# A change to a kernel

A Trainium2 kernel in raw Bass. Each change is traced through the code before it is run; then its result is given, and at the end why.

## The inputs

From the reference program:

~~~python
kernel_name = 'mk_seq_postln_d1_jaxref_r4_17ef04'
~~~

The reference program's inputs, by name, type and shape:

~~~text
L0_attn_x: float32 [32, 512, 256]
L0_attn_Wk: float32 [256, 256]
L0_attn_Wv: float32 [256, 256]
L0_attn_Wr: float32 [256, 256]
L0_attn_Wo: float32 [256, 256]
L0_attn_spatial_decay: float32 [256]
L0_attn_spatial_first: float32 [256]
L0_attn_mix_k: float32 [256]
L0_attn_mix_v: float32 [256]
L0_attn_mix_r: float32 [256]
L0_ffn_attention_mask: float32 [4, 1, 1024, 1024]
L0_ffn_position_ids: int32 [4, 1024]
L0_ffn_router_w: float32 [256, 1]
L0_ffn_router_b: float32 [1]
L0_ffn_wq: float32 [256, 256]
L0_ffn_wk: float32 [256, 256]
L0_ffn_wv: float32 [256, 256]
L0_ffn_wo: float32 [256, 256]
L0_ffn_w1: float32 [256, 1024]
L0_ffn_w2: float32 [1024, 256]
L0_ffn_ln1: float32 [256]
L0_ffn_ln2: float32 [256]
~~~

## The kernel

This version passes the check below. Parts that the changes do not touch are left out, as marked.

~~~python
import concourse.bass as bass
from concourse import mybir
from contextlib import ExitStack
import numpy as np
def rwkv_then_selected_block_kernel(nc, x_tok, x_chan, w_attn, columns, mask_rows, positions,
                                    router_w, router_b, w_qk, w_v, w_o, w_up, w_down,
                                    out):
    fp32 = mybir.dt.float32
    i32 = mybir.dt.int32
    u32 = mybir.dt.uint32
    ALU = mybir.AluOpType
    ACT = mybir.ActivationFunctionType
    AX = mybir.AxisListType
    P = 128
    B, T, C = x_tok.shape
    CC = C // P
    TJ = T // P
    HALF = C // 4
    EPS = 1e-5
    RING = 4
    DEN_EXP = 32
    LN2 = 0.6931471805599453
    K = T // 8
    KC = K - 1
    NP = B // 2
# ... lines 26 to 38 left out
    with ctx:
        def sb(name, shape, dt=fp32):
            return ctx.enter_context(nc.sbuf_tensor(name, shape, dt))
        def sem(name):
            return ctx.enter_context(nc.semaphore(name))
# ... lines 44 to 49 left out
        ident = sb("ident", [P, P])
        cols = sb("cols", [P, 4 * CC + 3])
        uw = cols[:, 0:2 * CC].rearrange("p (a c) -> p a c", c=CC)
        gains = cols[:, 2 * CC:4 * CC].rearrange("p (a c) -> p a c", c=CC)
# ... lines 54 to 56 left out
        rwb = sb("rwb", [P, C])
# ... lines 58 to 62 left out
        lnbias = sb("lnbias", [P, 2])
        MEAN, VAR, DOT, VE, VN, S1, S2 = range(7)
        stats_all = sb("stats_all", [P, B, TJ, 7])
        weights = sb("weights", [P, TJ * B])
        tokval = sb("tokval", [P, B, TJ, 2])
        ptok = sb("ptok", [P, MB, TJ], i32)
        ARENA = 34000
        arena = sb("arena", [P, ARENA])
        top = [0]
        def place(*shape):
            n = 1
            for s in shape:
                n *= s
            a = arena[:, top[0]:top[0] + n]
            top[0] += n
            assert top[0] <= ARENA, top[0]
            if len(shape) == 2:
                a = a.rearrange("p (a b) -> p a b", b=shape[1])
            elif len(shape) == 3:
                a = a.rearrange("p (a b c) -> p a b c", b=shape[1], c=shape[2])
            return a
        def both(*shape):
            return [place(*shape), place(*shape)]
# ... lines 86 to 92 stand in the diff
        ab = both(2 * CC, T)
        aa = [x[:, 0:CC, :] for x in ab]
        bb = [x[:, CC:2 * CC, :] for x in ab]
        ld = both(CC, T)
        gg = both(CC, T)
        junk = place(TJ, C)
        diff = place(T)
        st6 = both(TJ, 6)
        stat = both(TJ, 7)
        nm = both(TJ)
        ps = ctx.enter_context(nc.psum_tensor("ps", [P, 8, 512], fp32))
        psK, psR, psV = ps[:, 0:2, :], ps[:, 2:4, :], ps[:, 4:6, :]
        psY = ps[:, 6:8, :].rearrange("p a (j c) -> p (a j) c", c=C)
        wseq = [sb("wseq0", [B, T]), sb("wseq1", [B, T])]
        topv = sb("topv", [B, K])
        topi = sb("topi", [B, K], u32)
        topf = sb("topf", [B, K])
        ones = sb("ones", [B, P])
        slots4 = sb("slots4", [B, 4, K])
        bcol = sb("bcol", [P, 3])
        bcol_i = sb("bcol_i", [P, 1], i32)
        sel = sb("sel", [P, 4, NP])
        row_i = sb("row_i", [P, NP], i32)
        msk_i = sb("msk_i", [P, NP], i32)
        slotval = sb("slotval", [P, NP, 2])
# ... lines 118 to 120 left out
        trg = sb("trg", [P, 2, NP, HD // 2])
        blk = sb("blk", [P, P // HD])
        bm = sb("bm", [P, 2])
# ... lines 124 to 130 stand in the diff
        xsel = place(NP, C)
        x1 = place(NP, C)
        mall = place(NP, K)
        after_mall = top[0]
        ib = place(NP, 2 * K)
        oh = place(NP, TJ, P)
        mrow = [place(T) for _ in range(RING)]
# ... lines 138 to 146 stand in the diff
        rtmp = place(2 * C)
        qT = both(CC, P)
        kblk = [place(CC, 2 * P) for _ in range(2)]
        sc = place(H, K)
        mx = both(H)
        pT = both(H // 2, P)
# ... lines 153 to 169 stand in the diff
        edges_zero = sem("edges_zero")
        ident_made = sem("ident_made")
        consts_made = sem("consts_made")
# ... lines 173 to 194 left out
        y_added = sem("y_added")
# ... lines 196 to 203 left out
        values_kept = sem("values_kept")
# ... lines 205 to 225 left out
        x_made = sem("x_made")
# ... lines 227 to 232 left out
        mall_done = sem("mall_done")
# ... lines 234 to 240 left out
        rope_done = sem("rope_done")
# ... lines 242 to 254 left out
        o_done = sem("o_done")
        o_turned = sem("o_turned")
        oT_done = sem("oT_done")
# ... lines 258 to 263 stand in the diff
        h2T_done = sem("h2T_done")
        up_ready = sem("up_ready")
        gelu_done = sem("gelu_done")
# ... lines 267 to 270 left out
        fbn_done = sem("fbn_done")
        fag_done = sem("fag_done")
        fvar_done = sem("fvar_done")
# ... lines 274 to 280 stand in the diff
        out_v = out.rearrange("b (p j) c -> b p j c", j=TJ)
        out_rows = out.rearrange("b t c -> (b t) c")
        def rstd_of(tile, at):
            return tile[:, at.n:at.n + 1] if isinstance(at.n, int) else tile[:, bass.ts(at.n, 1)]
# ... lines 285 to 292 stand in the diff
            for k in range(RING):
                period(At(0, k))
            with eng.Fori(1, B // RING) as i:
                for k in range(RING):
                    period(At(i, k))
            for k in range(DEPTH):
                period(At(B // RING, k))
        class At:
            def __init__(self, i, k, ring=RING):
                self.i, self.k, self.ring = i + k // ring, k % ring, ring
                self.n = self.i * ring + self.k
                self.par, self.turn = self.k % 2, self.i * (ring // 2) + self.k // 2
            def back(self, d):
                return At(self.i, self.k - d, self.ring)
            def exists(self):
                return not isinstance(self.n, int) or 0 <= self.n < B
            def below(self, count):
                return not isinstance(self.n, int) or self.n < count
            def is_pair(self, back):
                return not isinstance(self.n, int) or 0 <= self.n - back < NP
            def had(self, d):
                return not isinstance(self.n, int) or self.n >= d
        def pairs(eng, period):
            for k in range(RING):
                period(At(0, k))
# ... lines 318 to 324 stand in the diff
                step(At(0, k, 2))
            with eng.Fori(1, count // 2 - 1) as i:
                for k in range(2):
# ... lines 328 to 330 left out
        def ahead(eng, period):
            for k in range(RING):
                period(At(0, k))
            with eng.Fori(1, NP // RING - 1) as i:
# ... lines 335 to 338 left out
        def plain(eng, step):
            for k in range(RING):
                step(At(0, k))
            with eng.Fori(1, NP // RING) as i:
                for k in range(RING):
                    step(At(i, k))
        @block.sync
        def _(sp):
            sp.dma_start(cols[:, :], columns).then_inc(small_in, 16)
            sp.dma_start(rwb[:, :], router_w.rearrange("(a c) -> a c", a=1).to_broadcast([P, C])).then_inc(small_in, 16)
            sp.dma_start(ptok[:, :, :], positions.rearrange("(b t) a -> b (t a)", b=MB)[:, 0:T].rearrange("b (p j) -> p b j", j=TJ)).then_inc(pos_in, 16)
            sp.dma_start(rbb[:, :], router_b.rearrange("(a c) -> a c", a=1).to_broadcast([P, 1])).then_inc(small_in, 16)
            def load_channels(s):
                if s.had(RING):
                    sp.wait_ge(r_ready, s.n - (RING - 1))
                else:
                    sp.wait_ge(edges_zero, 2 * RING)
                sp.dma_start(xs[s.k][0:HALF, 1:T], x_chan[s.n, 0:HALF, 0:T - 1]).then_inc(chan_in[s.k], 16)
# ... lines 357 to 370 stand in the diff
            for k in range(RING):
                period(At(0, k))
            for dst, src in ((wqk, w_qk), (wv, w_v), (wo, w_o), (wup, w_up), (wdn, w_down)):
                sp.dma_start(dst[:, :, :], src.rearrange("(c p) o -> p c o", p=P)).then_inc(w2_in, 16)
# ... lines 375 to 381 stand in the diff
            g = nc.gpsimd
            g.memset(ident[:, :], 0.0).then_inc(ident_made, 1)
            pool.wait_ge(ident_made, 1)
            g.affine_select(out=ident[:, :], in_=ident[:, :], compare_op=ALU.not_equal, fill=1.0,
# ... lines 386 to 389 left out
            g.memset(lnbias[:, 0:1], -DEN_EXP * LN2).then_inc(consts_made, 1)
            g.memset(lnbias[:, 1:2], 1e-6).then_inc(consts_made, 1)
# ... lines 392 to 403 left out
            def wait_apart(semaphore, value):
                pool.wait_ge(semaphore, value)
                if not isinstance(value, int):
                    g.tensor_tensor(tick[:, :], mhalf[:, 0:1], phalf[:, 0:1], ALU.add)
# ... lines 408 to 421 left out
            def log_sum_of(s):
                pool.wait_ge(ls_done, s.n + 1)
                g.tensor_tensor(ld[s.par][:, :, :], ld[s.par][:, :, :], er[s.par][:, :, :], ALU.add).then_inc(sum_done, 1)
            def scale_of(s):
# ... lines 426 to 428 left out
                g.tensor_tensor(stat[s.par][:, :, S1:S2 + 1], stat[s.par][:, :, VE:VN + 1], mhalf[:, 0:2 * TJ].rearrange("p (j a) -> p j a", a=2), ALU.pow).then_inc(s2_done, 1)
            differences_of(At(0, 0))
            mixes_of(At(0, 0))
            def period(at):
                nxt = at.back(-1)
                if nxt.exists():
                    differences_of(nxt)
                if nxt.exists():
                    mixes_of(nxt)
                if at.had(1) and at.back(1).exists():
                    log_sum_of(at.back(1))
                if at.had(3) and at.back(3).exists():
# ... lines 441 to 443 left out
            with pool.Fori(1, B // RING - 1) as i:
                for k in range(RING):
                    period(At(i, k))
            for k in range(RING + DEPTH):
                period(At(B // RING - 1, k))
            def store_group(n):
                pool.wait_ge(outr_done, n + 1)
                for q in range(GP * n, GP * (n + 1)):
                    g.indirect_dma_start(out_rows, bass.IndirectOffsetOnAxis(ap=row_i[:, q:q + 1], axis=0),
                                         outr[:, q, :], None).then_inc(scattered, 16)
# ... lines 454 to 467 stand in the diff
                if g_ >= 1:
                    store_group(g_ - 1)
            store_group(NG - 1)
            pool.wait_ge(scattered, 16 * NP)
        @block.tensor
        def _(pe):
            mm = nc.tensor.matmul
            def projections(s):
                pe.wait_ge(mixed, s.n + 1)
                for m, ps, ready, used in ((0, psK, k_ready, ek_done), (1, psV, v_ready, ekv_done), (2, psR, r_ready, er_done)):
                    if s.had(1):
                        pe.wait_ge(used, s.n)
                    for o in range(CC):
                        for c in range(CC):
                            rhs = xm[s.par][:, m, :] if c == 0 else xc[s.k][:, c, :]
                            last = mm(ps[:, o, :], wa[:, m, c, o * P:(o + 1) * P], rhs, start=(c == 0), stop=(c == CC - 1))
                    last.then_inc(ready, 1)
            def outputs(s):
                pe.wait_ge(g_ready, s.n + 1)
                if s.had(1):
                    pe.wait_ge(y_added, s.n)
                for j in range(TJ):
                    for c in range(CC):
                        last = mm(psY[:, j, :], gg[s.par][:, c, j * P:(j + 1) * P], wa[:, 3, c, :], start=(c == 0), stop=(c == CC - 1))
                last.then_inc(y_ready, 1)
            def period(at):
                if at.exists():
                    projections(at)
                if at.had(2) and at.back(2).exists():
# ... lines 497 to 502 left out
            pe.wait_ge(y_added, B)
            for j in range(TJ):
                last = nc.tensor.transpose(ps[0:B, 7, j * P:(j + 1) * P], weights[:, j * B:(j + 1) * B], ident[:, :])
            last.then_inc(w_turned, 1)
            def slots_turn(i):
                for h in range(2):
                    last = mm(ps[h * K:(h + 1) * K, 5 + i // 2, i * NP:(i + 1) * NP], slots4[:, i, :], ident[0:B, h:B:2], start=True, stop=True)
# ... lines 510 to 513 left out
            for i in range(4):
                pe.wait_ge(spread_made, i + 1)
                mm(ps[:, i, :], ones[:, :], spread[0:B, i, :], start=True, stop=True).then_inc(ib_ready, 1)
            pe.wait_ge(slots_ready, 1)
            slots_turn(2)
            slots_turn(3).then_inc(slots_turned, 1)
            def pick_values(at):
# ... lines 521 to 531 stand in the diff
                if at.had(2):
                    pe.wait_ge(mt_copied, at.n - 1)
                for j in range(TJ):
                    last = nc.tensor.transpose(ps[:, at.par, j * P:(j + 1) * P],
                                               mrow[at.k].rearrange("p (q j) -> p j q", j=TJ)[:, j, :], ident[:, :])
                last.then_inc(mt_turned, 1)
            def mask_pick(at):
                pe.wait_ge(mt_copied, at.n + 1)
                if at.had(2):
                    pe.wait_ge(mall_done, at.n - 1)
                for j in range(TJ):
                    last = mm(ps[:, 2 + at.par, 0:P], mrt[at.par][:, j, :], oh[:, at.n, j, :], start=(j == 0), stop=(j == TJ - 1))
# ... lines 544 to 548 left out
            def mask_period(at):
                if at.back(-1).below(NP):
# ... lines 551 to 553 left out
            def project_qk(at):
                pe.wait_ge(hnT_done, at.n + 1)
                if at.had(1):
                    pe.wait_ge(rope_done, at.n)
                for c in range(CC):
                    last = mm(ps[:, 7, :], hnT[at.par][:, c, :], wqk[:, c, :], start=(c == 0), stop=(c == CC - 1))
# ... lines 560 to 573 left out
            def o_turn(at):
                pe.wait_ge(o_done, at.n + 1)
                if at.had(1):
                    pe.wait_ge(x1_done, at.n)
# ... lines 578 to 580 left out
            def hn_turn(at):
# ... lines 582 to 585 left out
                for c in range(CC):
                    last = nc.tensor.transpose(ps[:, 5, c * P:(c + 1) * P], hn[at.par][:, c * P:(c + 1) * P], ident[:, :])
                last.then_inc(hn_turned, 1)
            def scores(at):
# ... lines 590 to 593 left out
                for b in range(2):
                    for c in range(CC):
                        for t in range(4):
                            rows = slice(32 * t, 32 * t + 32)
                            keys = kblk[at.par][rows, c, :].rearrange("p (h k) -> p h k", h=2)
                            last = mm(ps[b * K:(b + 1) * K, t, c * P:(c + 1) * P].rearrange("p (h k) -> p h k", h=2),
                                      qT[at.par][rows, c, b * K:(b + 1) * K], keys[:, :, b * K:(b + 1) * K], start=True, stop=True)
                last.then_inc(scores_ready, 1)
            def qk_turn(at, hn_before):
                pe.wait_ge(rope_done, at.n + 1)
                pe.wait_ge(hnT_done, hn_before)
                for c in range(4):
                    last = nc.tensor.transpose(ps[:, 5, c * P:(c + 1) * P], rq[at.par][:, c * P:(c + 1) * P], ident[:, :])
                last.then_inc(qk_turned, 1)
            def values(at, v_before):
                pe.wait_ge(pT_done, at.n + 1)
                pe.wait_ge(vblk_done, v_before)
                for b in range(2):
                    for hp in range(H // 2):
                        last = mm(ps[b * K:(b + 1) * K, 4, hp * 34:(hp + 1) * 34], pT[at.par][:, hp % 4 * CC + hp // 4, b * K:(b + 1) * K],
                                  vblk[at.k][:, b, hp * 34:(hp + 1) * 34], start=True, stop=True)
                last.then_inc(pv_ready, 1)
            def project_o(at):
                pe.wait_ge(oT_done, at.n + 1)
# ... lines 618 to 623 stand in the diff
                if at.is_pair(2):
                    p_turn(at.back(2))
                if at.below(NP):
                    project_v(at)
                if at.is_pair(3):
                    o_turn(at.back(3))
                if at.back(-1).below(NP):
                    hn_turn(at.back(-1))
                if at.is_pair(1):
# ... lines 633 to 653 stand in the diff
                    if g.had(1):
                        pe.wait_ge(gelu_done, FC // 2 * (g.n - 1) + k + 1)
                    for h in range(2):
                        f = 2 * k + h
                        for c in range(CC):
                            last = mm(ps[:, k, h * GP * P:(h + 1) * GP * P], wup[:, c, f * P:(f + 1) * P],
                                      h2T[:, c, bass.ts(g.n, GP * P)], start=(c == 0), stop=(c == CC - 1))
                    last.then_inc(up_ready, 1)
            def down(g):
# ... lines 663 to 665 left out
                for i in range(GP):
                    for f in range(FC):
                        last = mm(ps[:, 4 + g.par, i * C:(i + 1) * C], uT[g.par][:, f, i * P:(i + 1) * P], wdn[:, f, :],
                                  start=(f == 0), stop=(f == FC - 1))
                last.then_inc(dn_ready, 1)
            def mlp_period(g):
                if g.back(-1).below(NG):
# ... lines 673 to 676 left out
        @block.scalar
        def _(act):
# ... lines 679 to 681 left out
            a.activation(euw[:, :, :], uw, ACT.Exp, scale=1.0 / T).then_inc(eu_made, 1)
            act.wait_ge(consts_made, 5)
            def exp_k_of(s):
# ... lines 685 to 687 left out
                a.activation(ek[s.par][:, :, :], psK[:, :, :], ACT.Exp).then_inc(ek_done, 1)
            def exp_r_of(s):
# ... lines 690 to 692 left out
                a.activation(er[s.par][:, :, :], psR[:, :, :], ACT.Exp, scale=-1.0).then_inc(er_done, 1)
            def ln_den_of(s):
# ... lines 695 to 697 left out
                a.activation(ld[s.par][:, :, :], bb[s.par][:, :, :], ACT.Ln, scale=2.0 ** -DEN_EXP).then_inc(ld_done, 1)
            def ln_gate_of(s):
                act.wait_ge(clamp_done, s.n + 1)
                a.activation(er[s.par][:, :, :], er[s.par][:, :, :], ACT.Ln, bias=1.0).then_inc(ls_done, 1)
            def reciprocal_of(s):
                act.wait_ge(sum_done, s.n + 1)
                a.activation(ld[s.par][:, :, :], ld[s.par][:, :, :], ACT.Exp, scale=-1.0, bias=lnbias[:, 0:1]).then_inc(rec_done, 1)
# ... lines 705 to 715 stand in the diff
                if at.had(1) and at.back(1).exists():
                    reciprocal_of(at.back(1))
                if at.exists():
# ... lines 719 to 721 left out
                if at.had(3) and at.back(3).exists():
# ... lines 723 to 725 left out
            for i in range(4):
                act.wait_ge(ib_ready, i + 1)
                a.activation(ib[:, 4 * i:4 * i + 4, :].rearrange("p n k -> p (n k)"), ps[:, i, :], ACT.Copy).then_inc(ib_copied, 1)
# ... lines 729 to 731 left out
            def mask_copy(at):
# ... lines 733 to 735 left out
                a.activation(mrt[at.par].rearrange("p c k -> p (c k)"), ps[:, at.par, :], ACT.Copy).then_inc(mt_copied, 1)
            def square_of(at):
                act.wait_ge(x_made, at.n + 1)
                if at.had(2):
                    act.wait_ge(ssq_done, at.n - 1)
                a.activation(squares[at.par], xsel[:, at.n, :], ACT.Square, accum_out=rstd_of(ssq, at)).then_inc(ssq_done, 1)
# ... lines 742 to 744 left out
            plain(act, slot_period)
            act.wait_ge(ssq_done, NP)
            a.activation(rstd[:, :], ssq[:, :], ACT.Ln, scale=1.0 / C, bias=lnbias[:, 1:2]).then_inc(rstd_done, 1)
            act.wait_ge(rstd_done, 1)
            a.activation(rstd[:, :], rstd[:, :], ACT.Exp, scale=-0.5).then_inc(rstd_done, 1)
# ... lines 750 to 756 left out
            def v_copy(at):
# ... lines 758 to 760 left out
                for b in range(2):
                    for h in range(2):
                        dst = vblk[at.k][h * K:(h + 1) * K, b, :].rearrange("p (n d) -> p n d", d=34)[:, :, h * HD:(h + 1) * HD]
                        src = ps[b * K:(b + 1) * K, 4, 0:C].rearrange("p (n d) -> p n d", d=2 * HD)[:, :, h * HD:(h + 1) * HD]
                        last = a.activation(dst, src, ACT.Copy)
                last.then_inc(vblk_done, 1)
            def exp_p(at):
# ... lines 768 to 770 left out
                a.activation(pr[at.par][:, :, 0:KC], sc[:, :, 0:KC], ACT.Exp).then_inc(exp_done, 1)
            def q_copy(at):
# ... lines 773 to 775 left out
                a.activation(qT[at.par].rearrange("p c k -> p (c k)"), ps[:, 5, 0:CC * P], ACT.Copy).then_inc(qT_done, 1)
            def k_copy(at):
                for h in range(2):
                    last = a.activation(kblk[at.par][:, :, h * P:(h + 1) * P], ps[:, 5, CC * P:2 * CC * P].rearrange("p (c k) -> p c k", c=CC),
                                        ACT.Copy, scale=bm[:, h:h + 1])
                last.then_inc(kblk_done, 1)
            def pT_copy(at):
# ... lines 783 to 785 left out
                a.activation(pT[at.par].rearrange("p n k -> p (n k)"), ps[:, 0:2, :].rearrange("p b k -> p (b k)"), ACT.Copy).then_inc(pT_done, 1)
            def oT_copy(at):
                act.wait_ge(o_turned, at.n + 1)
# ... lines 789 to 795 stand in the diff
                    v_copy(at)
                if at.is_pair(3):
                    oT_copy(at.back(3))
                if at.back(-1).below(NP):
                    hnT_copy(at.back(-1))
# ... lines 801 to 823 stand in the diff
                for k in range(FC // 2):
                    act.wait_ge(up_ready, FC // 2 * g.n + k + 1)
                    a.activation(uT[g.par][:, 2 * k:2 * k + 2, :].rearrange("p f n -> p (f n)"), ps[:, k, :], ACT.Gelu_apprx_tanh).then_inc(gelu_done, 1)
            by_twos(act, NG, gelu_of)
        @block.vector
        def _(dve):
# ... lines 830 to 838 left out
            v.tensor_scalar(bcol[:, 1:2], bcol[:, 0:1], float(T), None, ALU.mult)
            v.tensor_scalar(bcol[:, 2:3], bcol[:, 0:1], float(MB - 1), 2048.0, ALU.min, ALU.mult)
            for j in range(TJ):
                v.tensor_scalar(tcol[:, j:j + 1], bcol[:, 0:1], float(TJ), float(j), ALU.mult, ALU.add)
            dve.wait_ge(pos_in, 16)
            v.tensor_copy(tokval[:, 0:MB, :, 1], ptok[:, :, :])
            v.tensor_copy(tokval[:, MB:B, :, 1], ptok[:, MB - 1, :].unsqueeze(1).to_broadcast([P, B - MB, TJ])).then_inc(b_made, 1)
# ... lines 846 to 848 left out
            v.reduce_sum(bm[:, :], blk[:, :].rearrange("p (n h) -> p h n", h=2), AX.X).then_inc(bm_made, 1)
            for c in range(CC):
                v.tensor_scalar(ewb[:, c, :], ewb[:, c, :], euw[:, 1, c:c + 1], None, ALU.mult).then_inc(ewb_made, 1)
            v.bn_stats(rwst[:, 0:6], rwb[:, :]).then_inc(rw_chain, 1)
# ... lines 853 to 855 left out
            v.tensor_scalar(rwb[:, :], rwb[:, :], rwst[:, 6:7], None, ALU.subtract).then_inc(rw_chain, 1)
            dve.wait_ge(rw_chain, 3)
            dve.wait_ge(ewb_made, 1 + CC)
            def recurrence_of(s):
# ... lines 860 to 862 left out
                v.tensor_tensor(ekv[:, :, :], ek[par][:, :, :], psV[:, :, :], ALU.mult).then_inc(ekv_done, 1)
# ... lines 864 to 867 left out
                for c in range(CC):
                    v.tensor_tensor_scan(bb[par][:, c, 1:T], ewb[:, c, 0:T - 1], ek[par][:, c, 0:T - 1], 0.0, ALU.mult, ALU.add)
                dve.wait_ge(ekv_done, s.n + 1)
                for c in range(CC):
                    last = v.tensor_tensor_scan(aa[par][:, c, 1:T], ewb[:, c, 0:T - 1], ekv[:, c, 0:T - 1], 0.0, ALU.mult, ALU.add)
                last.then_inc(scan_done, 1)
                dve.wait_ge(scan_done, s.n + 1)
                for c in range(CC):
                    last = v.scalar_tensor_tensor(bb[par][:, c, :], ek[par][:, c, :], euw[:, 0, c:c + 1], bb[par][:, c, :], ALU.mult, ALU.add)
                last.then_inc(den_done, 1)
                for c in range(CC):
                    last = v.scalar_tensor_tensor(aa[par][:, c, :], ekv[:, c, :], euw[:, 0, c:c + 1], aa[par][:, c, :], ALU.mult, ALU.add)
# ... lines 880 to 883 left out
            def gate_of(s):
# ... lines 885 to 889 left out
                for c in range(CC):
                    last = v.tensor_tensor(gg[par][:, c, :].rearrange("p (j q) -> p q j", j=TJ),
                                           aa[par][:, c, :].rearrange("p (q j) -> p q j", j=TJ),
                                           ld[par][:, c, :].rearrange("p (q j) -> p q j", j=TJ), ALU.mult)
                last.then_inc(g_ready, 1)
# ... lines 895 to 910 stand in the diff
                last.then_inc(aggr_done, 1)
                dve.wait_ge(aggr_done, s.n + 1)
                v.tensor_scalar(stat[par][:, :, VE], stat[par][:, :, VAR], EPS, None, ALU.add)
                v.tensor_scalar(stat[par][:, :, VN], stat[par][:, :, VAR], 1.0 + EPS / 4, EPS * EPS / 4, ALU.mult, ALU.add).then_inc(t2_done, 1)
            def shift_of(s):
                dve.wait_ge(s2_done, s.n + 1)
                v.scalar_tensor_tensor(nm[s.par][:, :], stat[s.par][:, :, MEAN], -1.0, stat[s.par][:, :, S2], ALU.mult, ALU.mult).then_inc(nm_done, 1)
                v.tensor_copy(stats_all[:, s.n, :, :], stat[s.par][:, :, :]).then_inc(stats_kept, 1)
            def period(at):
                if at.exists():
                    recurrence_of(at)
                if at.exists():
                    clamp_of(at)
                if at.had(1) and at.back(1).exists():
                    gate_of(at.back(1))
                if at.had(3) and at.back(3).exists():
                    shift_of(at.back(3))
                if at.had(2) and at.back(2).exists():
# ... lines 929 to 931 left out
            def link(ins):
                n_chain[0] += 1
                ins.then_inc(dve_chain, 1)
                dve.wait_ge(dve_chain, n_chain[0])
            dve.wait_ge(stats_kept, B)
            link(v.tensor_tensor(weights[:, :].rearrange("p (j b) -> p b j", j=TJ), stats_all[:, :, :, DOT], stats_all[:, :, :, S1], ALU.mult))
            v.tensor_scalar(weights[:, :], weights[:, :], rbb[:, 0:1], None, ALU.add).then_inc(w_ready, 1)
            link(v.tensor_tensor(tokval[:, :, :, 0], stats_all[:, :, :, VN], stats_all[:, :, :, S2], ALU.mult))
            link(v.tensor_tensor(tokval[:, :, :, 0], tokval[:, :, :, 0], stats_all[:, :, :, S1], ALU.mult))
            dve.wait_ge(w_turned, 1)
            link(v.tensor_copy(wseq[0][:, :].rearrange("b (p j) -> b j p", j=TJ), ps[0:B, 7, :].rearrange("b (j p) -> b j p", j=TJ)))
            for r in range(K // 8):
                eight = slice(8 * r, 8 * r + 8)
                link(v.max(topv[:, eight], wseq[r % 2][:, :]))
                link(v.max_index(topi[:, eight], topv[:, eight], wseq[r % 2][:, :]))
                if r < K // 8 - 1:
                    link(v.match_replace(wseq[1 - r % 2][:, :], topv[:, eight], wseq[r % 2][:, :], NEG))
            link(v.tensor_copy(topf[:, :], topi[:, :]))
            v.tensor_scalar(slots4[:, 0, :], topf[:, :], bcol[0:B, 1:2], None, ALU.add)
            v.tensor_scalar(slots4[:, 1, :], topf[:, :], 2.0, bcol[0:B, 2:3], ALU.mult, ALU.add).then_inc(idx_listed, 1)
            for i in range(4):
                v.tensor_tensor(spread[0:B, i, :].rearrange("b (n k) -> b n k", k=K), topf[:, :].unsqueeze(1).to_broadcast([B, B // 4, K]),
                                ident[0:B, i * B // 4:(i + 1) * B // 4].unsqueeze(2).to_broadcast([B, B // 4, K]), ALU.mult).then_inc(spread_made, 1)
            dve.wait_ge(idx_turned, 1)
            v.tensor_copy(row_i[:, :], ps[:, 5, 0:NP]).then_inc(idx_ready, 1)
            v.tensor_copy(msk_i[:, :], ps[:, 5, NP:2 * NP]).then_inc(idx_ready, 1)
            link(v.tensor_scalar(slots4[:, 3, :], topv[:, :], topv[:, K - 1:K], -1.0, ALU.is_gt, ALU.mult))
            v.tensor_scalar(slots4[:, 3, :], slots4[:, 3, :], 2.0, None, ALU.add)
            v.tensor_copy(slots4[:, 2, 0:KC], topv[:, 0:KC])
            v.memset(slots4[:, 2, KC:K], 0.0).then_inc(slots_ready, 1)
# ... lines 962 to 964 left out
            for par in range(2):
                v.memset(pr[par][:, :, KC:K], 0.0).then_inc(zeros_made, 1)
            dve.wait_ge(zeros_made, RING + 2)
            for k in range(RING):
                for h in range(2):
                    v.memset(vblk[k][h * K:(h + 1) * K, :, :].rearrange("p b (n d) -> p (b n) d", d=34)[:, :, 32 + h:33 + h], 1.0).then_inc(zeros_made, 1)
            dve.wait_ge(slots_turned, 1)
            v.tensor_copy(sel[:, 2:4, :].rearrange("p a n -> p (a n)"), ps[:, 6, 2 * NP:4 * NP]).then_inc(sel_made, 1)
            dve.wait_ge(sel_made, 1)
            def one_hot(at):
                v.tensor_tensor(oh[:, at.n, :, :], ib[:, at.n, :].unsqueeze(1).to_broadcast([P, TJ, P]),
# ... lines 976 to 984 stand in the diff
                if at.back(-2).below(NP):
                    one_hot(at.back(-2))
                keep_values(at)
# ... lines 988 to 993 left out
            dve.wait_ge(values_kept, NP)
            dve.wait_ge(inv_made, HD // 2)
            HF = HD // 2
            link(v.tensor_tensor(ang[:, :].rearrange("p (n d) -> p n d", d=HF), slotval[:, :, 1].unsqueeze(2).to_broadcast([P, NP, HF]),
                                 inv[:, :].unsqueeze(1).to_broadcast([P, NP, HF]), ALU.mult))
            v.tensor_scalar(trn[:, 0, :], ang[:, :], TWO_PI_INV, 0.25, ALU.mult, ALU.add)
            link(v.tensor_scalar(trn[:, 1, :], ang[:, :], TWO_PI_INV, None, ALU.mult))
            link(v.tensor_scalar(trn[:, :, :], trn[:, :, :], MAGIC, MAGIC, ALU.add, ALU.subtract))
            trf = trg[:, :, :, :].rearrange("p a n d -> p a (n d)")
            twice = ang[:, :].unsqueeze(1).to_broadcast([P, 2, NP * HF])
            link(v.scalar_tensor_tensor(trf, trn[:, :, :], -C1, twice, ALU.mult, ALU.add))
            link(v.scalar_tensor_tensor(trf, trn[:, :, :], -C2, trf, ALU.mult, ALU.add))
            link(v.scalar_tensor_tensor(trf, trn[:, :, :], -C3, trf, ALU.mult, ALU.add))
            link(v.tensor_scalar(trf[:, 0, :], trf[:, 0, :], HALF_PI, None, ALU.add))
            v.tensor_scalar(trn[:, :, :], trf, PI, -PI, ALU.min, ALU.max).then_inc(ang_ready, 1)
            def mask_keep(at):
                dve.wait_ge(mm_done, at.n + 1)
                for b in range(2):
                    block = slice(b * K, (b + 1) * K)
                    last = v.tensor_copy(mall[block, at.n, :], ps[block, 2 + at.par, block])
                last.then_inc(mall_done, 1)
# ... lines 1015 to 1018 left out
            plain(dve, slot_period)
            mask_keep(At(NP // RING, -1))
            dve.wait_ge(rstd_done, 2)
            dve.wait_ge(mall_done, NP)
            dve.wait_ge(sin_done, 1)
            def normed(at):
                if at.had(2):
                    dve.wait_ge(hn_turned, at.n - 1)
                v.tensor_scalar(hn[at.par], xsel[:, at.n, :], rstd_of(rstd, at), None, ALU.mult).then_inc(hn_made, 1)
            def softmax_in(at):
                dve.wait_ge(scores_ready, at.n + 1)
                if at.had(1):
                    dve.wait_ge(exp_done, at.n)
                mask = mall[:, at.n, :].unsqueeze(1).unsqueeze(1).to_broadcast([P, 4, 4, K])
                v.tensor_tensor(sc.rearrange("p (t h) k -> p t h k", t=4), ps[:, 0:4, 0:256].rearrange("p t (h k) -> p t h k", k=K),
                                mask, ALU.add).then_inc(s_done, 1)
                dve.wait_ge(s_done, at.n + 1)
                v.tensor_reduce(mx[at.par], sc[:, :, 0:KC], AX.X, ALU.max).then_inc(mx_done, 1)
                dve.wait_ge(mx_done, at.n + 1)
                v.tensor_tensor(sc[:, :, 0:KC], sc[:, :, 0:KC], mx[at.par].unsqueeze(2).to_broadcast([P, H, KC]),
                                ALU.subtract).then_inc(sub_done, 1)
            def rope(at):
# ... lines 1041 to 1046 left out
                cos = trg[:, 0, at.n, :].unsqueeze(1)
                sin = trg[:, 1, at.n, :].unsqueeze(1)
                v.tensor_tensor(dst, src, cos.unsqueeze(1).to_broadcast([P, 2 * H, 2, HF]), ALU.mult)
                for half in range(2):
                    last = v.tensor_tensor(tmp[:, :, half, :], src[:, :, 1 - half, :], sin.to_broadcast([P, 2 * H, HF]), ALU.mult)
                last.then_inc(rope_part, 1)
                dve.wait_ge(rope_part, at.n + 1)
                for half, op in ((0, ALU.subtract), (1, ALU.add)):
                    last = v.tensor_tensor(dst[:, :, half, :], dst[:, :, half, :], tmp[:, :, half, :], op)
                last.then_inc(rope_done, 1)
            def output_of(at):
# ... lines 1058 to 1063 left out
                v.tensor_tensor(osb[at.par].rearrange("p (n h d) -> p n h d", h=2, d=HD), o[:, :, 0:32].rearrange("p n (h d) -> p n h d", h=2),
                                rd[at.par].rearrange("p (n h) -> p n h", h=2).unsqueeze(3).to_broadcast([P, H // 2, 2, HD]),
                                ALU.mult).then_inc(o_done, 1)
            def residual(at):
                dve.wait_ge(wo_ready, at.n + 1)
                v.tensor_tensor(x1[:, at.n, :], ps[:, 6, 0:C], xsel[:, at.n, :], ALU.add).then_inc(x1_done, 1)
            def att_period(at):
                if at.below(NP):
                    rope(at)
                if at.back(-2).below(NP):
                    normed(at.back(-2))
                if at.is_pair(1):
                    softmax_in(at.back(1))
                if at.is_pair(2):
                    output_of(at.back(2))
                if at.is_pair(3):
                    residual(at.back(3))
# ... lines 1081 to 1096 stand in the diff
                v.tensor_tensor(x2g, ps[:, 4 + g.par, :].rearrange("p (i c) -> p i c", c=C), x1[:, pair0, :], ALU.add).then_inc(x2_read, 1)
                dve.wait_ge(x2_read, g.n + 1)
                v.tensor_tensor(x2g, x2g, sel[:, 2, pair0].unsqueeze(2).to_broadcast([P, GP, C]), ALU.mult).then_inc(x2_weighted, 1)
                dve.wait_ge(x2_weighted, g.n + 1)
                v.tensor_tensor(x2g, x2g, xshare[:, pair0, :], ALU.add).then_inc(x2_done, 1)
                dve.wait_ge(x2_done, g.n + 1)
                for i in range(GP):
                    last = v.bn_stats(f[:, i, 0:6], x2g[:, i, :])
# ... lines 1105 to 1111 left out
                v.tensor_scalar(f[:, :, 8], f[:, :, 7], EPS, None, ALU.add).then_inc(fvar_done, 1)
                dve.wait_ge(fpow_done, g.n + 1)
                for i in range(GP):
                    last = v.tensor_scalar(outr[:, pair_at(g, i), :].rearrange("p a c -> p (a c)"), x2g[:, i, :],
                                           f[:, i, 6:7], f[:, i, 9:10], ALU.subtract, ALU.mult)
# ... lines 1117 to 1147 left out
~~~

## The check

Each version is built for the chip and then run in the instruction-level simulator with its race detector on. The run must end, and the outputs must be finite and agree with the reference within bounds. A version can fail by a data race, a semaphore race, a deadlock, NaN or inf, wrong values, a read of memory that it has not written, or a refusal by the build. The simulator fills memory that was never written with NaN and refuses most reads of bytes that still belong to an earlier tile.

## Change 1, to the kernel above

~~~diff
--- before.py
+++ after.py
@@ -86,7 +86,7 @@
         xs = [place(T) for _ in range(4)]
         xc = [place(CC, T) for _ in range(4)]
         xm = both(3, T)
-        xt = both(TJ, C)
+        xt = [place(TJ, C) for _ in range(RING)]
         ek = both(CC, T)
         er = both(CC, T)
         ekv = place(CC, T)
@@ -124,7 +124,7 @@
         tcol = sb("tcol", [P, TJ])
         ssq = sb("ssq", [P, NP])
         rstd = sb("rstd", [P, NP])
-        rstd2 = sb("rstd2", [P, NP])
+        norm2 = [sb("norm2_0", [P, 3]), sb("norm2_1", [P, 3])]
         fst = sb("fst", [P, 2, GP, 10])
         dtick = sb("dtick", [P, 1])
         top[0] = 0
@@ -138,9 +138,16 @@
         mrt = both(TJ, P)
         squares = both(C)
         spread = place(4, 512)
+        assert top[0] <= ARENA - 4224
+        top[0] = ARENA - 4224
         pr = both(H, K)
         vblk = [place(2, H // 2 * 34) for _ in range(RING)]
         top[0] = after_mall
+        h2T = place(CC, NP * P)
+        hn2 = both(C)
+        squares2 = both(C)
+        xshare = place(NP, C)
+        after_shares = top[0]
         hn = both(C)
         hnT = both(CC, P)
         rq = both(2 * C)
@@ -153,17 +160,14 @@
         rd = both(H)
         osb = both(C)
         oT = both(CC, P)
-        top[0] = after_mall
-        h2T = place(CC, NP * P)
+        assert top[0] <= ARENA - 4224
+        top[0] = after_shares
         uT = both(FC, GP * P)
-        hn2 = both(C)
         x2 = both(GP, C)
         outr = place(NP, C)
-        sq2 = outr
-        xshare = place(NP, C)
         chan_in = [sem(f"chan_in{p}") for p in range(4)]
-        tok_in = [sem(f"tok_in{p}") for p in range(2)]
-        row_out = [sem(f"row_out{p}") for p in range(2)]
+        tok_in = [sem(f"tok_in{p}") for p in range(4)]
+        row_out = [sem(f"row_out{p}") for p in range(4)]
         w_in = sem("w_in")
         w2_in = sem("w2_in")
         small_in = sem("small_in")
@@ -258,6 +262,7 @@
         wo_ready = sem("wo_ready")
         x1_done = sem("x1_done")
         ssq2_done = sem("ssq2_done")
+        ln2_done = sem("ln2_done")
         rstd2_done = sem("rstd2_done")
         hn2_made = sem("hn2_made")
         hn2_turned = sem("hn2_turned")
@@ -274,7 +279,8 @@
         fpow_done = sem("fpow_done")
         outr_done = sem("outr_done")
         scattered = sem("scattered")
-        rows_in = [sem(f"rows_in{k}") for k in range(RING)]
+        rows_in = sem("rows_in")
+        shares_made = sem("shares_made")
         mrow_in = [sem(f"mrow_in{k}") for k in range(4)]
         chan_v = x_chan.rearrange("b (c p) t -> b p c t", p=P)
         tok_v = x_tok.rearrange("b (p j) c -> b p j c", j=TJ)
@@ -285,8 +291,8 @@
         def pair_at(g, i):
             return slice(GP * g.n + i, GP * g.n + i + 1) if isinstance(g.n, int) else bass.ds(g.n * GP + i, 1)
         def first_part_over(eng):
-            for par in range(2):
-                eng.wait_ge(row_out[par], 16 * (B // 2))
+            for k in range(RING):
+                eng.wait_ge(row_out[k], 16 * (B // RING))
         block = ctx.enter_context(nc.Block())
         DEPTH = 3
         def periods(eng, period):
@@ -318,7 +324,7 @@
             with eng.Fori(1, NP // RING - 1) as i:
                 for k in range(RING):
                     period(At(i, k))
-            for k in range(RING + 3):
+            for k in range(RING + 4):
                 period(At(NP // RING - 1, k))
         def by_twos(eng, count, step):
             for k in range(2):
@@ -357,14 +363,14 @@
                 sp.dma_start(xs[s.k][HALF:P, 0:T - 1], x_chan[s.n, HALF:P, 1:T]).then_inc(chan_in[s.k], 16)
                 sp.dma_start(xc[s.k][:, :, :], chan_v[s.n]).then_inc(chan_in[s.k], 16)
             def load_tokens(s):
-                if s.had(2):
-                    sp.wait_ge(row_out[s.par], 16 * s.turn)
-                sp.dma_start(xt[s.par][:, :, :], tok_v[s.n]).then_inc(tok_in[s.par], 16)
+                if s.had(RING):
+                    sp.wait_ge(row_out[s.k], 16 * s.i)
+                sp.dma_start(xt[s.k][:, :, :], tok_v[s.n]).then_inc(tok_in[s.k], 16)
             def period(at):
                 if at.back(-2).exists():
                     load_channels(at.back(-2))
-                if at.had(1):
-                    load_tokens(at.back(1))
+                if at.exists():
+                    load_tokens(at)
             load_channels(At(0, 0))
             sp.dma_start(wa[:, :, :, :], w_attn.rearrange("m (c p) o -> p m c o", p=P)).then_inc(w_in, 16)
             load_channels(At(0, 1))
@@ -375,7 +381,7 @@
             with sp.Fori(1, B // RING - 1) as i:
                 for k in range(RING):
                     period(At(i, k))
-            for k in range(RING + 1):
+            for k in range(RING):
                 period(At(B // RING - 1, k))
         @block.gpsimd
         def _(pool):
@@ -454,14 +460,16 @@
             pool.wait_ge(idx_ready, 2)
             first_part_over(pool)
             for q in range(NP):
-                if q >= RING:
-                    pool.wait_ge(x_made, q - RING + 1)
                 g.indirect_dma_start(xsel[:, q, :], None, out_rows,
-                                     bass.IndirectOffsetOnAxis(ap=row_i[:, q:q + 1], axis=0)).then_inc(rows_in[q % RING], 16)
+                                     bass.IndirectOffsetOnAxis(ap=row_i[:, q:q + 1], axis=0)).then_inc(rows_in, 16)
+            for q in range(NP):
                 if q >= RING:
                     pool.wait_ge(mt_turned, q - RING + 1)
                 g.indirect_dma_start(mrow[q % RING], None, mask_rows,
                                      bass.IndirectOffsetOnAxis(ap=msk_i[:, q:q + 1], axis=0)).then_inc(mrow_in[q % RING], 16)
+            pool.wait_ge(x_made, NP)
+            pool.wait_ge(mall_done, NP)
+            g.tensor_tensor(xshare, xsel, sel[:, 3, :].unsqueeze(2).to_broadcast([P, NP, C]), ALU.mult).then_inc(shares_made, 1)
             for g_ in range(NG):
                 pool.wait_ge(fvar_done, g_ + 1)
                 g.tensor_tensor(fst[:, g_ % 2, :, 9], fst[:, g_ % 2, :, 8], mhalf[:, 0:GP], ALU.pow).then_inc(fpow_done, 1)
@@ -521,11 +529,9 @@
                 pe.wait_ge(oh_made, at.n + 1)
                 if at.had(2):
                     pe.wait_ge(values_kept, at.n - 1)
-                for b in range(2):
-                    for j in range(TJ):
-                        seq = 2 * at.n + b
-                        last = mm(ps[b * K:(b + 1) * K, 6 + at.par, 0:2], oh[:, at.n, j, b * K:(b + 1) * K], tokval[:, seq, j, :],
-                                  start=(j == 0), stop=(j == TJ - 1))
+                for j in range(TJ):
+                    last = mm(ps[:, 6 + at.par, 0:4], oh[:, at.n, j, :], tokval[:, 2 * at.n:2 * at.n + 2, j, :],
+                              start=(j == 0), stop=(j == TJ - 1))
                 last.then_inc(values_picked, 1)
             def mask_turn(at):
                 pe.wait_ge(mrow_in[at.k], 16 * (at.i + 1))
@@ -618,6 +624,12 @@
                 for c in range(CC):
                     last = mm(ps[:, 6, 0:C], oT[at.par][:, c, :], wo[:, c, :], start=(c == 0), stop=(c == CC - 1))
                 last.then_inc(wo_ready, 1)
+            def hn2_turn(at, q_before):
+                pe.wait_ge(hn2_made, at.n + 1)
+                pe.wait_ge(rope_done, q_before)
+                for c in range(CC):
+                    last = nc.tensor.transpose(ps[:, 7, c * P:(c + 1) * P], hn2[at.par][:, c * P:(c + 1) * P], ident[:, :])
+                last.then_inc(hn2_turned, 1)
             def att_period(at):
                 if at.below(NP):
                     project_qk(at)
@@ -633,21 +645,17 @@
                     scores(at.back(1))
                 if at.below(NP):
                     qk_turn(at, at.n + 2 if at.back(-1).below(NP) else NP)
+                if at.is_pair(4):
+                    hn2_turn(at.back(4), at.n + 1 if at.below(NP) else NP)
                 if at.is_pair(2):
                     values(at.back(2), at.n + 1 if at.below(NP) else NP)
+                if at.is_pair(4):
+                    pe.wait_ge(h2T_done, at.back(4).n + 1)
                 if at.is_pair(3):
                     project_o(at.back(3))
             pe.wait_ge(w2_in, 5 * 16)
             hn_turn(At(0, 0))
             pairs(pe, att_period)
-            def hn2_turn(at):
-                pe.wait_ge(hn2_made, at.n + 1)
-                if at.had(2):
-                    pe.wait_ge(h2T_done, at.n - 1)
-                for c in range(CC):
-                    last = nc.tensor.transpose(ps[:, 6 + at.par, c * P:(c + 1) * P], hn2[at.par][:, c * P:(c + 1) * P], ident[:, :])
-                last.then_inc(hn2_turned, 1)
-            plain(pe, hn2_turn)
             def up(g):
                 pe.wait_ge(h2T_done, GP * (g.n + 1))
                 for k in range(FC // 2):
@@ -705,11 +713,11 @@
             def rows_of(s):
                 act.wait_ge(nm_done, s.n + 1)
                 for j in range(TJ):
-                    last = a.activation(xt[s.par][:, j, :], xt[s.par][:, j, :], ACT.Identity,
+                    last = a.activation(xt[s.k][:, j, :], xt[s.k][:, j, :], ACT.Identity,
                                         scale=stat[s.par][:, j, S2:S2 + 1], bias=nm[s.par][:, j:j + 1])
                 last.then_inc(rows_done, 1)
                 act.wait_ge(rows_done, s.n + 1)
-                act.dma_start(out_v[s.n], xt[s.par][:, :, :]).then_inc(row_out[s.par], 16)
+                act.dma_start(out_v[s.n], xt[s.k][:, :, :]).then_inc(row_out[s.k], 16)
             def period(at):
                 if at.exists():
                     exp_k_of(at)
@@ -789,7 +797,22 @@
                 if at.had(2):
                     act.wait_ge(wo_ready, at.n - 1)
                 a.activation(oT[at.par].rearrange("p c k -> p (c k)"), ps[:, 6, 0:C], ACT.Copy).then_inc(oT_done, 1)
+            def norm2_of(at):
+                act.wait_ge(x1_done, at.n + 1)
+                a.activation(squares2[at.par], x1[:, at.n, :], ACT.Square, accum_out=norm2[at.par][:, 0:1]).then_inc(ssq2_done, 1)
+                act.wait_ge(ssq2_done, at.n + 1)
+                a.activation(norm2[at.par][:, 1:2], norm2[at.par][:, 0:1], ACT.Ln, scale=1.0 / C, bias=lnbias[:, 1:2]).then_inc(ln2_done, 1)
+                act.wait_ge(ln2_done, at.n + 1)
+                a.activation(norm2[at.par][:, 2:3], norm2[at.par][:, 1:2], ACT.Exp, scale=-0.5).then_inc(rstd2_done, 1)
+                a.activation(hn2[at.par], x1[:, at.n, :], ACT.Copy, scale=norm2[at.par][:, 2:3]).then_inc(hn2_made, 1)
+            def h2T_copy(at):
+                act.wait_ge(hn2_turned, at.n + 1)
+                for c in range(CC):
+                    last = a.activation(h2T[:, c, bass.ts(at.n, P)], ps[:, 7, c * P:(c + 1) * P], ACT.Copy, scale=gains[:, 1, c:c + 1])
+                last.then_inc(h2T_done, 1)
             def att_period(at):
+                if at.is_pair(4):
+                    norm2_of(at.back(4))
                 if at.is_pair(2):
                     pT_copy(at.back(2))
                 if at.below(NP):
@@ -801,23 +824,15 @@
                 if at.below(NP):
                     q_copy(at)
                     k_copy(at)
+                if at.is_pair(4):
+                    h2T_copy(at.back(4))
                 if at.is_pair(1):
                     exp_p(at.back(1))
             hnT_copy(At(0, 0))
             act.wait_ge(bm_made, 1)
             act.wait_ge(zeros_made, 3 * RING + 2)
             pairs(act, att_period)
-            act.wait_ge(ssq2_done, 1)
-            a.activation(rstd2[:, :], ssq[:, :], ACT.Ln, scale=1.0 / C, bias=lnbias[:, 1:2]).then_inc(rstd2_done, 1)
-            act.wait_ge(rstd2_done, 1)
-            a.activation(rstd2[:, :], rstd2[:, :], ACT.Exp, scale=-0.5).then_inc(rstd2_done, 1)
             a.preload_act_table(ACT.Gelu_apprx_tanh)
-            def h2T_copy(at):
-                act.wait_ge(hn2_turned, at.n + 1)
-                for c in range(CC):
-                    last = a.activation(h2T[:, c, bass.ts(at.n, P)], ps[:, 6 + at.par, c * P:(c + 1) * P], ACT.Copy, scale=gains[:, 1, c:c + 1])
-                last.then_inc(h2T_done, 1)
-            plain(act, h2T_copy)
             def gelu_of(g):
                 if g.had(2):
                     act.wait_ge(dn_ready, g.n - 1)
@@ -895,16 +910,16 @@
             def statistics_of(s):
                 par = s.par
                 dve.wait_ge(y_ready, s.n + 1)
-                dve.wait_ge(tok_in[par], 16 * (s.turn + 1))
-                v.tensor_tensor(xt[par][:, :, :], psY[:, :, :], xt[par][:, :, :], ALU.add).then_inc(y_added, 1)
+                dve.wait_ge(tok_in[s.k], 16 * (s.i + 1))
+                v.tensor_tensor(xt[s.k][:, :, :], psY[:, :, :], xt[s.k][:, :, :], ALU.add).then_inc(y_added, 1)
                 dve.wait_ge(y_added, s.n + 1)
                 for j in range(TJ):
-                    last = v.bn_stats(st6[par][:, j, :], xt[par][:, j, :])
+                    last = v.bn_stats(st6[par][:, j, :], xt[s.k][:, j, :])
                 last.then_inc(bn_done, 1)
                 for j in range(TJ):
                     if j == TJ - 1:
                         dve.wait_ge(bn_done, s.n + 1)
-                    v.tensor_tensor_reduce(junk[:, j, :], xt[par][:, j, :], rwb[:, :], 1.0, 0.0, ALU.mult, ALU.add,
+                    v.tensor_tensor_reduce(junk[:, j, :], xt[s.k][:, j, :], rwb[:, :], 1.0, 0.0, ALU.mult, ALU.add,
                                            stat[par][:, j, 2:3])
                 for j in range(TJ):
                     last = v.bn_aggr(stat[par][:, j, 0:2], st6[par][:, j, :])
@@ -976,9 +991,12 @@
                                 tcol[:, :].unsqueeze(2).to_broadcast([P, TJ, P]), ALU.is_equal).then_inc(oh_made, 1)
             def keep_values(at):
                 dve.wait_ge(values_picked, at.n + 1)
-                v.tensor_copy(slotval[:, at.n, :], ps[:, 6 + at.par, 0:2]).then_inc(values_kept, 1)
+                for b in range(2):
+                    block = slice(b * K, (b + 1) * K)
+                    last = v.tensor_copy(slotval[block, at.n, :], ps[block, 6 + at.par, 2 * b:2 * b + 2])
+                last.then_inc(values_kept, 1)
             def x_of(at):
-                dve.wait_ge(rows_in[at.k], 16 * (at.i + 1))
+                dve.wait_ge(rows_in, 16 * NP)
                 dve.wait_ge(values_kept, at.n + 1)
                 v.tensor_scalar(xsel[:, at.n, :], xsel[:, at.n, :], slotval[:, at.n, 0:1], None, ALU.mult).then_inc(x_made, 1)
             def pick_period(at):
@@ -1081,16 +1099,8 @@
             normed(At(0, 0))
             normed(At(0, 1))
             pairs(dve, att_period)
+            dve.wait_ge(shares_made, 1)
             dve.wait_ge(x1_done, NP)
-            link(v.tensor_tensor(sq2, x1, x1, ALU.mult))
-            v.tensor_tensor(xshare, xsel, sel[:, 3, :].unsqueeze(2).to_broadcast([P, NP, C]), ALU.mult)
-            v.reduce_sum(ssq[:, :], sq2, AX.X).then_inc(ssq2_done, 1)
-            dve.wait_ge(rstd2_done, 2)
-            def normed2(at):
-                if at.had(2):
-                    dve.wait_ge(hn2_turned, at.n - 1)
-                v.tensor_scalar(hn2[at.par], x1[:, at.n, :], rstd_of(rstd2, at), None, ALU.mult).then_inc(hn2_made, 1)
-            plain(dve, normed2)
             def finish(g):
                 x2g, f, pair0 = x2[g.par], fst[:, g.par, :, :], bass.ts(g.n, GP)
                 dve.wait_ge(dn_ready, g.n + 1)
~~~

### Trace

1. Hunks in order.
- `xt` goes from two slots to four (arena, first part).
- `rstd2` becomes `norm2`, two [P, 3] tiles.
- `pr` and `vblk` move to the arena's top 4224 words; `h2T`, `hn2`, new `squares2` and `xshare` now start at `after_mall`; `hn` to `oT` follow; `uT`, `x2`, `outr` start at `after_shares`.
- `tok_in` and `row_out` become four semaphores each; `ln2_done` and `shares_made` are new; `rows_in` becomes one.
- `first_part_over` waits on four semaphores; `pairs` drains one period more.
- sync: `load_tokens` runs one period earlier, by `s.k` and `s.i`.
- gpsimd: xsel gathers are issued without `x_made` waits, mask gathers come second, and the `xshare` multiply is added.
- tensor: `pick_values` writes 4 columns over all partitions; `hn2_turn` moves into `att_period` on bank 7, with an `h2T_done` wait.
- scalar: `rows_of` uses `s.k`; `norm2_of` and `h2T_copy` join `att_period`; the bulk rstd2 code goes.
- vector: `xt` indexing, `keep_values`, the `rows_in` wait; the sq2, xshare, ssq and normed2 block goes.

2. Shapes. `psK` is two banks used as CC by T, and `spread` is 4 x 512 with B/4 rows of K. That gives CC=2, T=512, C=256, TJ=4, K=64, B=32, NP=16, H=16, HD=16.

3. Does the arena fit? First part: xs 2048, xc to 6144, xm to 9216, xt to 13312, ek 15360, er 17408, ekv 18432, ab 22528, ld 24576, gg 26624, junk 27648, diff 28160, the small ones 28272. Second part: xsel 4096, x1 8192, mall 9216, ib 11264, oh 19456, mrow 21504, mrt 22528, squares 23040, spread 25088. `pr` (2048) plus `vblk` (2176) is 4224, so [29776, 34000) is filled exactly. Attention: h2T 13312, hn2 13824, squares2 14336, xshare 18432, hn to oT end at 26688, below 29776. Both asserts hold. With GP=2 and FC=8, `outr` ends at 27648.

4. Does the larger `xt` [9216, 13312) collide with later users while its store is in flight? `ib` covers xt[0:2] and `oh` covers xt[2:4]. The wait ahead of the `ib` copy is among the left-out lines. `oh` is computed from `ib`, so whatever orders the `ib` write after the stores orders `oh` too, provided it runs through `first_part_over`, which now waits 16 * 8 = 128 on each of four slots. Each slot has 8 stores, so the count is exact.

5. Token loading. n=0..3: no wait, slot k. n=4: `sp.wait_ge(row_out[s.k], 16 * s.i)` is 16, the store of n=0. n=17: slot 1, 64, four stores. n=31: slot 3, 112. Statistics wait `16 * (s.i + 1)`, which for n=31 is 128. One transfer is in flight per slot, so a count cannot be met by a mix. For a cycle: period n of sync blocks on row n-4, stored in scalar period n-1, which needs channels up to n, loaded by period n-2. No cycle there.

6. Gathers. All 16 xsel gathers write different rows and add to `rows_in`; the only wait is `16 * NP` = 256, the full total, so no partial sum is used. The mask gathers keep `mt_turned` and their four semaphores.

7. `pick_values`: lhsT is 128 x 128, the rhs is [128, 2, 2], the output 4 columns of one bank. `keep_values` takes rows 0-63 columns 0:2 and rows 64-127 columns 2:4. This selects seq 2n and 2n+1 as before.

8. `xshare` on gpsimd overlays `oh`. Last readers of `oh` are `one_hot`'s consumers `pick_values` and `mask_pick`; `pool.wait_ge(mall_done, NP)` follows the last `mask_pick`, and `x_made` follows the values. `sel` was written on vector before `x_made`. Operands are all in SBUF. `finish` comes after `dve.wait_ge(shares_made, 1)`.

9. Bank 7. In PE period n, `project_qk(n)` writes it, rope(n) reads it, and `hn2_turn(n-4)` waits `rope_done` n+1 before writing. `h2T_copy(n-4)` reads, and PE waits `h2T_done` n-3 before the next `project_qk`. For n=4: rope_done 5, h2T_done 1. For n=19 (last of `range(RING + 4)`): NP=16 and h2T_done 16. Pair 15 is reached.

10. Deadlock in that order? Scalar period n opens with `act.wait_ge(x1_done, at.n + 1)` for n-4, made by residual in vector period n-1, after `project_o(n-4)` in PE period n-1, which waits for h2T of n-5. h2T of n-5 needs norm2 of n-5, whose x1 came one period earlier. In scalar period n, `h2T_copy` stands before `exp_p(n-1)`; PE does `hn2_turn` after `scores` and before `values(n-2)`, whose pT copy is early in the same scalar period. No cycle.

11. `norm2_of` itself, line by line on ScalarE, pair 0:
- Square writes norm2[0][:, 0:1], ssq2_done=1; `act.wait_ge(ssq2_done, at.n + 1)` waits 1.
- Ln reads column 0 and writes column 1, ln2_done=1; `act.wait_ge(ln2_done, at.n + 1)` waits 1.
- Exp reads column 1 and writes column 2: `.then_inc(rstd2_done, 1)`.
- Next: `a.activation(hn2[at.par], x1[:, at.n, :], ACT.Copy, scale=norm2[at.par][:, 2:3])`.

Is there a wait on `rstd2_done` between the last two? None is printed, and this block is shown whole. The old code had `dve.wait_ge(rstd2_done, 2)`, removed with the vector block, and nothing replaces it; the semaphore is now raised and, in the printed lines, never waited on.

12. Could in-order issue cover it? The Trainium skill's VectorE page says that an engine's own consecutive instructions do not make a read after write safe without a semaphore, and names a ScalarE accumulator output used as the next op's `scale` operand as read stale on trn2. Here the [P, 1] scale is the Exp output of the instruction just before, with no instruction between. The surrounding code takes the same care elsewhere: `act.wait_ge(rstd_done, 1)` between Ln and Exp, and the two waits just above. So the Exp write and the Copy's scale read of norm2[par][:, 2:3] are unordered, for every pair 0 to 15. For pairs 0 and 1 the stale bytes would also be never-written ones.

13. Other reuse: hn2[par] is rewritten two pairs later, after scalar itself waited `hn2_turned` in `h2T_copy`. `hn` over `oh` is written after `dve.wait_ge(mall_done, NP)`. `uT` over `hn`..`kblk` follows `up_ready`, behind all attention matmuls. These hold.

14. Weighing: the slots, the bank 7 handover and the gather counts stand as far as the printed lines show. The missing wait between Exp and the scaled Copy exists on every schedule and is met at pair 0, before any output is compared. The forecast is a data race on `norm2` reported by the race detector.

Verdict before the run: it fails with a data race (chance of passing: 4 in 100).

### Result

The version failed with a data race.

~~~text
RaceCondition: Single-core race (core 0)
READ(norm2_0) without proper synchronization with prior op WRITE(norm2_0) which is Activation instruction #407, but this READ is only synchronized with Activation instructions through #406.
Prior Instruction I-2961 : ACT Activation wait:S[ln2_done]>=R[Activation_tmp_2946] out=[dt.float32@norm2_0_set+2:[[3, 128], [1, 1]]] in=[dt.float32@norm2_0_set+1:[[3, 128], [1, 1]], 0, -0.5, 0] func=ActivationFunctionType.Exp  update:S[rstd2_done]++1
Current Instruction I-2962 : ACT Activation out=[dt.float32@arena_set+13312:[[34000, 128], [1, 256]]] in=[dt.float32@arena_set:R[Activation_tmp_2955][[34000, 128], [1, 256]], 0, dt.float32@norm2_0_set+2:[[3, 128], [1, 1]], 0] func=ActivationFunctionType.Copy  update:S[hn2_made]++1
~~~

## Trying a fix

Step 11 found this fault: I-2961 is the Exp that writes `norm2_0` column 2 and raises `rstd2_done`, and I-2962 is the Copy that reads it as `scale`. The read is covered only through Activation #406, the Ln, while the Exp is #407.

~~~diff
--- before.py
+++ after.py
@@ -805,4 +805,5 @@
                 act.wait_ge(ln2_done, at.n + 1)
                 a.activation(norm2[at.par][:, 2:3], norm2[at.par][:, 1:2], ACT.Exp, scale=-0.5).then_inc(rstd2_done, 1)
+                act.wait_ge(rstd2_done, at.n + 1)
                 a.activation(hn2[at.par], x1[:, at.n, :], ACT.Copy, scale=norm2[at.par][:, 2:3]).then_inc(hn2_made, 1)
             def h2T_copy(at):
~~~

The Exp of pair n raises `rstd2_done` to n + 1, and the new wait asks for exactly that count, 16 at pair 15. The increment comes from an instruction already issued on the same engine, so the wait adds no cycle between engines. The remaining risk is a second fault hidden behind this first one: the arena overlays, the bank 7 handover, or left-out waits that still count the old periods. Chance of passing: 77 in 100.

The patched version passed the check.

The pass confirms that the wait closes the Exp to Copy race, and that no second fault stops this check; the patched version was not run on a chip. The patch cures the fault: `rstd2_done` is raised once a pair, so `at.n + 1` counts this pair's Exp and no later one. It gives up only the Copy's start before the Exp completes, and keeps the whole change.

## Why change 1 failed

The deciding rule is that program order on one engine does not order a read after a write. The Trainium skill's VectorE page states it, and its measured ScalarE case is an accumulator output read stale as the next op's `scale`; the Exp's plain output is not that case, though a chip may well read a stale value here too. Before the change, `dve.wait_ge(rstd2_done, 2)` stood ahead of `normed2`'s reads.

The trace in hindsight. Step 11 decided it by going through the chain of `norm2_of` and finding `rstd2_done` raised but not waited on; step 12 gave the rule. The arena totals of step 3 and the waits of steps 5 and 6 hold on recount. Step 4 leaned on left-out waits ahead of the `ib` copy and said so. The patched version's pass, keeping the slots, the bank 7 handover and the gathers, supports steps 3 to 10 in the simulator only.

To carry over. When work moves onto another engine or into one engine's chain, check for each read that a wait or an explicit drain, directly or through other waits, orders it after the write it needs. This holds for a tile of any size, and also when the read is the very next instruction on the engine that wrote it. A semaphore that is raised and never waited on, as `rstd2_done` was, is a sign to look for such a read.
